# A change to a kernel

A Trainium2 kernel in raw Bass for eight cores. Each change is traced through the code before it is run; then its result is given, and at the end why.

## The inputs

From the reference program:

~~~python
kernel_name = 'mk_prb_d1_jaxref_1024_8ed6ed'
def setup_inputs(seed: int = 0):
    np.random.seed(seed)
    _w = jnp.asarray
    def _L0_attn_setup():
        import jax, jax.numpy as jnp
        import numpy as np
        N_HEADS = 16
        D_MODEL = 1024
        SEQ_LEN = 2048
        BATCH = 4
        key = jax.random.key(seed)
        k1, k2, k3 = jax.random.split(key, 3)
        std = 1.0 / np.sqrt(D_MODEL)
        x = jax.random.normal(k1, (BATCH, SEQ_LEN, D_MODEL), dtype=jnp.float32)
        w_qkv = std * jax.random.normal(k2, (D_MODEL, 3 * D_MODEL), dtype=jnp.float32)
        w_o = std * jax.random.normal(k3, (D_MODEL, D_MODEL), dtype=jnp.float32)
        return {'x': x, 'w_qkv': w_qkv, 'w_o': w_o}
    _L0_attn_in = _L0_attn_setup()
    def _L0_ffn_setup():
        import jax, jax.numpy as jnp
        import numpy as np
        B, T, D, F, E = (2, 1024, 1024, 4096, 8)
        EPS = 1e-06
        key = jax.random.key(seed)
        k = jax.random.split(key, 5)
        scale = 0.02
        return {'x': jax.random.normal(k[0], (B, T, D), dtype=jnp.float32), 'rms_w': jnp.ones((D,), dtype=jnp.float32), 'gate_w': jax.random.normal(k[1], (E, D), dtype=jnp.float32) * scale, 'W1': jax.random.normal(k[2], (E, D, F), dtype=jnp.float32) * scale, 'b1': jnp.zeros((E, F), dtype=jnp.float32), 'W2': jax.random.normal(k[3], (E, F, D), dtype=jnp.float32) * scale, 'b2': jnp.zeros((E, D), dtype=jnp.float32)}
    _L0_ffn_in = _L0_ffn_setup()
    _d = {
        "L0_attn_x": _L0_attn_in["x"],
        "L0_attn_w_qkv": _L0_attn_in["w_qkv"],
        "L0_attn_w_o": _L0_attn_in["w_o"],
        "L0_ffn_rms_w": _L0_ffn_in["rms_w"],
        "L0_ffn_gate_w": _L0_ffn_in["gate_w"],
        "L0_ffn_W1": _L0_ffn_in["W1"],
        "L0_ffn_b1": _L0_ffn_in["b1"],
        "L0_ffn_W2": _L0_ffn_in["W2"],
        "L0_ffn_b2": _L0_ffn_in["b2"],
    }
    _x0 = _d["L0_attn_x"]
    _d["L0_attn_x"] = jax.random.normal(jax.random.fold_in(jax.random.key(seed), 1), (2, 8192, 1024), dtype=_x0.dtype)
    del _x0
    return _d
~~~

## The kernel

This version passes the check below. Parts that the changes do not touch are left out, as marked.

~~~python
import numpy as np
import ml_dtypes
import concourse.bass as bass
import concourse.mybir as mybir
from concourse.bass import IndirectOffsetOnAxis
from concourse.bass_utils import run_bass_kernel_spmd
from contextlib import ExitStack
F32 = mybir.dt.float32
BF16 = mybir.dt.bfloat16
I32 = mybir.dt.int32
AF = mybir.ActivationFunctionType
ALU = mybir.AluOpType
AX = mybir.AxisListType
B, S, D = 2, 8192, 1024
H = 16
FF, NE = 4096, 8
TOWN, NCH = 2048, 16
NG = 16
NPAIR = 8
NB = 23
SC = 1.0 / 32.0
EPS_LN, EPS_RMS = 1e-5, 1e-6
NXR = 6
NXN = 4
NR = 3
NPT = 5
LAG = 3
VS = 66
RTF_J, RTF_B, RTF_P, RTF_E = 0, 128, 128 + 8 * NB, 128 + 8 * NB + 4
RTF_N = RTF_E + 128
ROUTE_STEPS = 13
NC0 = 2
class Unit:
    def __init__(self, p, t, kbs, c0):
        self.p, self.t, self.kbs, self.c0 = p, t, kbs, c0
        self.w = 128 * (4 - c0)
        self.diag = kbs[0] >= 16 * t
        self.first = kbs[0] == 0
        self.last = kbs[-1] == 16 * t + 15
# ... lines 40 to 52 left out
class Slot:
    def __init__(self, u, pv):
        self.u, self.pv, self.items = u, pv, []
class Plan:
    def __init__(self):
        self.units = U = _units()
        n = len(U)
        self.per = per = n // NPAIR
        self.slots = [Slot(None, None) for _ in range(4)]
# ... lines 62 to 66 left out
        u0 = 4
        tend = [u0 + u for u in range(n) if U[u].last]
        def spread(s0, s1, items):
            m = s1 - s0
            for i, it in enumerate(items):
                self.slots[s0 + i * m // len(items)].items.append(it)
        def pieces(p, g):
            return ([("K", p, g, a) for a in range(4)] + [("Q", p, g, 0)]
                    + [("V", p, g, a) for a in range(4)])
# ... lines 76 to 107 left out
        for s in tend[3:-1]:
            a_, b_ = self.slots[s + LAG + 1], self.slots[s + LAG + 2]
            mv = [it for it in b_.items if it[0] in ("K", "Q", "V")]
            b_.items = [it for it in b_.items if it not in mv]
            a_.items += mv
        busy = {s + LAG + k for s in tend for k in (0, 1, 2)}
        g0 = u0 + per + 2
        for ch in range(NCH):
            b = g0 + 15 * ch
            self.slots[b].items.append(("gload", ch))
            free = [s for s in range(b + 5, b + 20) if s not in busy]
            for k in range(4):
                self.slots[free[k]].items.append(("gdve", ch, k))
            self.slots[free[4]].items.append(("Y", 0, ch, 0))
            self.slots[free[4]].items.append(("gst", ch))
            self.slots[free[6]].items.append(("Y", 1, ch, 0))
# ... lines 124 to 131 left out
        self.slots[free[2]].items.append(("gexp",))
        for k in range(ROUTE_STEPS):
            self.slots[free[4 + k]].items.append(("tail",))
        b = free[4 + ROUTE_STEPS] - 20
        for ch in range(NCH):
            self.slots[b + 24 + 4 * ch].items.append(("xload", ch))
        self.last_of = last_of = {"K": 3, "Q": 0, "V": 3, "T": 0, "G": 0, "R": 0, "X": 0, "Y": 0}
        self.bank, self.prev, self.fin = {}, {}, {}
        holder, running, lastbank, end_slot = [None, None], set(), 1, {}
        for si, sl in enumerate(self.slots):
            for it in sl.items:
                if it[0] not in last_of:
                    continue
# ... lines 145 to 152 left out
                    lastbank = k
                    running.add(jb)
                if it[3] == last_of[it[0]]:
                    running.discard(jb)
                    self.fin[jb] = len(self.fin)
                    end_slot[jb] = si
        self.use_last = {}
        for jb in self.fin:
            if jb[0] in ("K", "Q", "V"):
                n_ = self.use(jb[1], jb[2])
                if n_ not in self.use_last or self.fin[jb] > self.fin[self.use_last[n_]]:
                    self.use_last[n_] = jb
        stored = max(i for i, sl in enumerate(self.slots) if ("store", NG - 1) in sl.items)
        for n_ in range(NG, NG * (NPAIR - 1)):
# ... lines 167 to 174 left out
    def use(self, p, g):
        return g if p < 2 else 16 * (p - 1) + g
class Waits:
    def __init__(self, eng):
        self.eng, self.seen = eng, {}
    def wait_ge(self, sem, n):
        if n > self.seen.get(sem.name, 0):
            self.seen[sem.name] = n
            self.eng.wait_ge(sem, n)
def _build():
    nc = bass.Bass("TRN2", target_bir_lowering=False)
    DT = nc.dram_tensor
# ... lines 187 to 192 left out
    w1q = DT("w1q", [NE * 4 * 128, 8 * 1024], F32, kind="ExternalInput").ap()
    w2q = DT("w2q", [NE * 4 * 128, 8 * 1024], F32, kind="ExternalInput").ap()
# ... lines 195 to 200 left out
    NSLOT = NB * 128
# ... lines 202 to 206 left out
    w2qb = DT("w2qb", [NE * 128, 8 * 1024], BF16, kind="Internal").ap()
    w1qb = DT("w1qb", [NE * 4 * 128, 8 * 1024], BF16, kind="Internal").ap()
    P = Plan()
    U = P.units
    def own_rows(ap, ch):
        return ap[512 * ch:512 * ch + 128, :]
    ctx = ExitStack()
    E = ctx.enter_context
    OT = E(nc.sbuf_tensor("OT", [128, NPAIR * TOWN], BF16))
    slot_i = E(nc.sbuf_tensor("msloti", [128, NCH], I32))
    wi32 = E(nc.sbuf_tensor("mwi32", [128, 4 * NB], I32))
    w20i = E(nc.sbuf_tensor("mw20i", [128, NB], I32))
    b1i32 = E(nc.sbuf_tensor("mb1i32", [128, NB], I32))
    b2i32 = E(nc.sbuf_tensor("mb2i32", [128, NB], I32))
    sc16 = E(nc.sbuf_tensor("msc16", [128, NCH], F32))
    pool = E(nc.sbuf_tensor("pool", [128, 53504], BF16))
    cut = [0]
    def carve(n):
        cut[0] += n
        return pool[:, cut[0] - n:cut[0]]
    KT0, VP0 = carve(S), carve(64 * 2 * VS)
    XT = [carve(8 * 512) for i in range(NR)]
    XR = [carve(2 * D).bitcast(F32) for i in range(NXR)]
    XN = [carve(D) for i in range(NXN)]
    WP = [carve(8 * 384) for i in range(2)]
    QT0 = carve(TOWN)
    W1S = [pool[:, q * 8192:(q + 1) * 8192] for q in range(4)]
    W2S = [pool[:, (4 + q) * 8192:(5 + q) * 8192] for q in range(2)]
    YSV = [pool[:, 49152 + i * 2 * D:49152 + (i + 1) * 2 * D].bitcast(F32) for i in range(2)]
    sem = nc.alloc_semaphore
    s_gw1 = [sem(f"s_gw1_{q}") for q in range(4)]
    s_gw2 = [sem(f"s_gw2_{q}") for q in range(4)]
    s_xsc = [sem(f"s_xscatter{i}") for i in range(4)]
    s_cast = sem("s_weight_cast")
    s_cast2 = sem("s_second_layer_cast")
    with ExitStack() as actx:
        Ea = actx.enter_context
        KT = [KT0, Ea(nc.sbuf_tensor("akt1", [128, S], BF16))[:]]
        VP = [VP0, Ea(nc.sbuf_tensor("avp1", [128, 64 * 2 * VS], BF16))[:]]
        QT = [QT0, Ea(nc.sbuf_tensor("aqt1", [128, TOWN], BF16))[:]]
        PT = [Ea(nc.sbuf_tensor(f"apt{i}", [128, 1024], BF16)) for i in range(NPT)]
        OB = [Ea(nc.sbuf_tensor(f"aob{i}", [128, 512], BF16)) for i in range(2)]
        rmsb = Ea(nc.sbuf_tensor("arms", [128, D], F32))
        cap = Ea(nc.sbuf_tensor("acap", [128, 4 * 128], BF16))
        idb = Ea(nc.sbuf_tensor("aid", [128, 128], BF16))
        rtc = Ea(nc.sbuf_tensor("artc", [128, 256], BF16))
        rtf = Ea(nc.sbuf_tensor("artf", [128, RTF_N], F32))
        gf = Ea(nc.sbuf_tensor("agf", [128, 8 * NE], F32))
        ghi = Ea(nc.sbuf_tensor("aghi", [128, 8 * NE], BF16))
        glo = Ea(nc.sbuf_tensor("aglo", [128, 8 * NE], BF16))
        eps5 = Ea(nc.sbuf_tensor("aeps5", [128, 1], F32))
        eps6 = Ea(nc.sbuf_tensor("aeps6", [128, 1], F32))
        bst = [Ea(nc.sbuf_tensor(f"abst{i}", [128, 48], F32)) for i in range(2)]
        mv = Ea(nc.sbuf_tensor("amv", [128, 128], F32))
        lnv = Ea(nc.sbuf_tensor("alnv", [128, 64], F32))
        rstd = Ea(nc.sbuf_tensor("arstd", [128, 64], F32))
        nmr = Ea(nc.sbuf_tensor("anmr", [128, 64], F32))
        msq = Ea(nc.sbuf_tensor("amsq", [128, NCH], F32))
        lnm = Ea(nc.sbuf_tensor("alnm", [128, NCH], F32))
        cc = Ea(nc.sbuf_tensor("acc", [128, NCH], F32))
        rl = Ea(nc.sbuf_tensor("arl", [128, 8], F32))
        Lg = Ea(nc.sbuf_tensor("aL", [128, 128], F32))
        Ld = Ea(nc.sbuf_tensor("aLd", [128, 128], F32))
        eg = Ea(nc.sbuf_tensor("aeg", [128, 128], F32))
        gmx = Ea(nc.sbuf_tensor("agmx", [128, NCH], F32))
        gsum = Ea(nc.sbuf_tensor("agsum", [128, NCH], F32))
        ohb = Ea(nc.sbuf_tensor("aoh", [128, 128], BF16))
        pt2 = Ea(nc.sbuf_tensor("apre", [128, 256], F32))
        off = Ea(nc.sbuf_tensor("aoff", [128, (NCH + 1) * NE], F32))
        t128 = Ea(nc.sbuf_tensor("at128", [128, 128], F32))
        nblk = Ea(nc.sbuf_tensor("anblk", [128, NE], F32))
        first = Ea(nc.sbuf_tensor("afirst", [128, NE], F32))
        base = Ea(nc.sbuf_tensor("abase", [128, NE], F32))
        slotf = Ea(nc.sbuf_tensor("aslotf", [128, NCH], F32))
        tb = Ea(nc.sbuf_tensor("atb", [128, NB * NE], F32))
        ebl = Ea(nc.sbuf_tensor("aebl", [128, NB], F32))
        skip = Ea(nc.sbuf_tensor("askip", [128, NB], F32))
        wif = Ea(nc.sbuf_tensor("awif", [128, 4 * NB], F32))
        w20f = Ea(nc.sbuf_tensor("aw20f", [128, NB], F32))
        bif = Ea(nc.sbuf_tensor("abif", [128, NB], F32))
        ps_s = [Ea(nc.psum_tensor(f"pss{i}", [128, 1024], F32)) for i in range(2)]
        ps_o = [Ea(nc.psum_tensor(f"pso{i}", [128, 512], F32)) for i in range(2)]
        ps_j = [Ea(nc.psum_tensor(f"psj{i}", [128, 512], F32)) for i in range(2)]
        XG = [XR[0], XR[1]]
        X2 = [XR[2], XR[3]]
        HL = [(XN[0], XN[1]), (XN[2], XN[3])]
        HLT = [(XR[4 + i].bitcast(BF16)[:, 0:1024], XR[4 + i].bitcast(BF16)[:, 1024:2048])
               for i in range(2)]
        XSB = [XR[i // 2].bitcast(BF16)[:, (i % 2) * 1024:(i % 2 + 1) * 1024] for i in range(4)]
# ... lines 296 to 301 left out
        s_xn = sem("s_normalised")
        s_xst = [sem(f"s_groups_stored{i}") for i in range(NR)]
# ... lines 304 to 308 left out
        s_zf = sem("s_zero_fill")
        s_qk = sem("s_scores")
        s_exp = sem("s_exp")
        s_msk = sem("s_masked")
        s_pv = sem("s_values")
        s_oev = sem("s_tile_out")
        s_pj = sem("s_job_sums")
        s_pjev = sem("s_job_out")
        s_dv = sem("s_dve_chain")
        s_ac = sem("s_act_chain")
        s_gx = [sem(f"s_gate_x{i}") for i in range(2)]
        s_cc = sem("s_cc")
        s_msq = sem("s_msq")
        s_hl = sem("s_gate_hilo")
        s_hs = [sem(f"s_gate_stored{i}") for i in range(2)]
        s_gd = sem("s_gate_diff")
        s_ge = sem("s_gate_exp")
        s_slot = sem("s_slots_ready")
        s_xch = [sem(f"s_xchunk{i}") for i in range(4)]
        with nc.Block("att") as blk:
            @blk.gpsimd
            def _(g_):
                w = Waits(g_)
                for p in range(2):
                    g_.dma_start(WP[p], wp[p * 128:(p + 1) * 128, :]).then_inc(s_w[p], 16)
                for e in range(NE):
                    w.wait_ge(s_xn, 4 * (2 + e * 14 // NE))
                    g_.dma_start(w2qb[e * 128:(e + 1) * 128, :], w2q[e * 512:e * 512 + 128, :]).then_inc(s_cast2, 16)
                for ci in range(NC0):
                    w.wait_ge(s_pv, 60 + 30 * ci)
                    g_.dma_start(w1qb[ci * 128:(ci + 1) * 128, :], w1q[ci * 128:(ci + 1) * 128, :]
                                 ).then_inc(s_cast, 16)
                for ph in range(1, NPAIR):
                    for p in ((2, 3) if ph == 1 else (ph + 2,)):
                        if p < NPAIR:
                            w.wait_ge(s_pj, P.fin[("V", p - 2, NG - 1)] + 1)
                            g_.dma_start(WP[p % 2], wp[p * 128:(p + 1) * 128, :]).then_inc(s_w[p % 2], 16)
                    if ph == 3:
                        w.wait_ge(s_slot, 1)
                        w.wait_ge(s_zf, 16 * NB)
                        for ch in range(NCH):
                            w.wait_ge(s_xch[ch % 4], 16 * (ch // 4 + 1))
                            g_.indirect_dma_start(
                                xsort_sp[:, :], IndirectOffsetOnAxis(slot_i[:, ch:ch + 1], 0),
                                XSB[ch % 4], None).then_inc(s_xsc[ch % 4], 16)
                    if ph == NPAIR - 1:
                        break
                    n0, n1 = NC0 + (ph - 1) * (32 - NC0) // 6, NC0 + ph * (32 - NC0) // 6
                    for ci in range(n0, n1):
                        w.wait_ge(s_pv, P.per * ph + (ci - n0) * P.per // (n1 - n0))
                        r = ci * 128
                        g_.dma_start(w1qb[r:r + 128, :], w1q[r:r + 128, :]).then_inc(s_cast, 16)
                last_row = g_.to_reg(NE * 512 - 1)
                u7 = P.per * (NPAIR - 1)
                w.wait_ge(s_cast, 16 * 32)
                w.wait_ge(s_cast2, 16 * NE)
                w.wait_ge(s_qk, u7)
                w.wait_ge(s_pv, u7)
                w.wait_ge(s_pj, P.fin[P.use_last[NG * (NPAIR - 1) - 1]] + 1)
                for i in range(4):
                    w.wait_ge(s_xsc[i], 16 * (NCH // 4))
                for q in range(4):
# ... lines 371 to 373 left out
                g_.indirect_dma_start(W2S[0], None, w2qb[:, :], IndirectOffsetOnAxis(w20i[:, 0:1], 0),
                                      bounds_check=g_.to_reg(NE * 128 - 1), oob_is_err=False).then_inc(s_gw2[0], 16)
                g_.indirect_dma_start(W2S[1], None, w2q[:, :], IndirectOffsetOnAxis(wi32[:, NB:NB + 1], 0),
                                      bounds_check=last_row, oob_is_err=False).then_inc(s_gw2[1], 16)
            @blk.sync
            def _(sy):
                w = Waits(sy)
                def load_x(s_):
                    if s_ >= NXR:
                        w.wait_ge(s_xn, s_ - NXR + 1)
                    sy.dma_start(XR[s_ % NXR], x_str[s_ * 128:(s_ + 1) * 128, :]).then_inc(s_x[s_ % NXR], 16)
                for s_ in range(NXR):
                    load_x(s_)
                sy.dma_start(idb[:], id_in).then_inc(s_id, 16)
                for dst, src in ((cap, cap_in), (rtc, rtc_in), (rtf, rtf_in),
                                 (rmsb, rms_bc), (gf, gate_t)):
                    sy.dma_start(dst[:], src).then_inc(s_cst, 16)
                for sl in P.slots:
                    for it in sl.items:
                        if it[0] == "zero":
                            w.wait_ge(s_ini, 1)
                            sy.dma_start(xsort_sp[it[1] * 128:(it[1] + 1) * 128, :],
                                         OT[:, 7 * TOWN:7 * TOWN + D]).then_inc(s_zf, 16)
                        elif it[0] == "prep":
                            s_ = 4 * it[1] + it[2]
                            if s_ + NXR < 4 * NG:
                                load_x(s_ + NXR)
                        elif it[0] == "store":
                            g = it[1]
                            w.wait_ge(s_pjev, P.fin[("X", 0, 4 * g + 3)] + 1)
                            sy.dma_start(xnt_sp[g * 128:(g + 1) * 128, :], XT[g % NR]).then_inc(s_xst[g % NR], 16)
                        elif it[0] == "reread":
                            n_ = it[1]
                            w.wait_ge(s_pj, P.fin[P.use_last[n_ - NR]] + 1)
                            for i in range(NR):
                                w.wait_ge(s_xst[i], 16 * len(range(i, NG, NR)))
                            sy.dma_start(XT[n_ % NR], xnt_sp[(n_ % NG) * 128:(n_ % NG + 1) * 128, :]
                                         ).then_inc(s_rr[n_ % NR], 16)
                        elif it[0] == "gload":
                            ch = it[1]
                            w.wait_ge(s_xn, 4 * NG)
                            if ch >= 2:
                                w.wait_ge(s_hl, ch - 1)
# ... lines 417 to 422 left out
                        elif it[0] == "xload":
                            ch = it[1]
                            w.wait_ge(s_slot, 1)
                            w.wait_ge(s_hs[0], 16 * (NCH // 2))
                            w.wait_ge(s_hs[1], 16 * (NCH // 2))
# ... lines 428 to 431 left out
            def _(t):
                w = Waits(t)
                def scores(u):
                    x = U[u]
                    w.wait_ge(s_exp, u - 1)
                    for g in range(4 * x.t, 4 * x.t + 4):
                        w.wait_ge(s_pjev, P.fin[("Q", x.p, g)] + 1)
                    w.wait_ge(s_pjev, P.fin[("K", x.p, x.kbs[-1] // 4)] + 1)
                    q0 = x.t * 512 + x.c0 * 128
                    for i, kb in enumerate(x.kbs):
                        for h in range(2):
                            ins = t.matmul(ps_s[u % 2][:, h * 512 + i * x.w:h * 512 + (i + 1) * x.w],
                                           KT[x.p % 2][h * 64:(h + 1) * 64, kb * 128:(kb + 1) * 128],
                                           QT[x.p % 2][h * 64:(h + 1) * 64, q0:q0 + x.w],
                                           start=True, stop=True)
                    ins.then_inc(s_qk, 1)
                def values(u):
                    x = U[u]
                    if x.first and u:
                        w.wait_ge(s_oev, P.tile_of[u - 1] + 1)
                    w.wait_ge(s_pjev, P.fin[("V", x.p, x.kbs[-1] // 4)] + 1)
                    if x.diag:
                        w.wait_ge(s_msk, P.mask_at[u])
                    else:
                        w.wait_ge(s_exp, u + 1)
                    for i, kb in enumerate(x.kbs):
                        for h in range(2):
                            for c in range(x.c0, 4):
                                a = h * 512 + i * x.w + (c - x.c0) * 128
                                ins = t.matmul(ps_o[h][:, c * 65:(c + 1) * 65],
                                               PT[u % NPT][:, a:a + 128], VPv[x.p % 2][:, kb, h, 0:65],
                                               start=(x.first and c == 0), stop=(x.last and i == 3 and c == 3),
                                               skip_group_check=True)
                    ins.then_inc(s_pv, 1)
                def group_ready(p, g):
                    n_ = P.use(p, g)
                    if n_ < NG:
                        w.wait_ge(s_pjev, P.fin[("X", 0, 4 * n_ + 3)] + 1)
                    else:
                        w.wait_ge(s_rr[n_ % NR], 16 * len(range(NG + (n_ - NG) % NR, n_ + 1, NR)))
                    return XT[n_ % NR].rearrange("p (c t) -> p c t", c=8)
                def piece(it):
                    kind, p, g, a = it
                    jb = it[:3]
                    ps = ps_j[P.bank[jb]]
                    if a == 0 and P.prev[jb] is not None:
                        w.wait_ge(s_pjev, P.fin[P.prev[jb]] + 1)
                    if kind in ("K", "Q", "V"):
                        w.wait_ge(s_w[p % 2], 16 * (p // 2 + 1))
                        xt = group_ready(p, g)
                        wv = WP[p % 2].rearrange("p (c j) -> p c j", c=8)
                    if kind == "K":
                        for cd in (2 * a, 2 * a + 1):
# ... lines 485 to 499 left out
                    elif kind == "X":
                        w.wait_ge(s_id, 16)
                        w.wait_ge(s_xn, g + 1)
                        for cd in range(8):
                            ins = t.transpose(ps[:].bitcast(BF16)[:, cd * 128:(cd + 1) * 128],
                                              XN[g % NXN][:, cd * 128:(cd + 1) * 128], idb[:])
                    elif kind == "Y":
                        w.wait_ge(s_hl, g + 1)
                        for cd in range(8):
                            ins = t.transpose(ps[:].bitcast(BF16)[:, cd * 128:(cd + 1) * 128],
                                              HL[g % 2][p][:, cd * 128:(cd + 1) * 128], idb[:])
                    elif kind == "G":
                        w.wait_ge(s_pjev, P.fin[("Y", 1, g)] + 1)
                        hiT = HLT[g % 2][0].rearrange("p (c t) -> p c t", c=8)
                        loT = HLT[g % 2][1].rearrange("p (c t) -> p c t", c=8)
                        for cd in range(8):
                            e0 = cd * NE
                            t.matmul(ps[:, 0:NE], hiT[:, cd, :], ghi[:, e0:e0 + NE], start=(cd == 0), stop=False)
                            t.matmul(ps[:, 0:NE], hiT[:, cd, :], glo[:, e0:e0 + NE], start=False, stop=False)
# ... lines 519 to 524 left out
                    if a == P.last_of[kind]:
                        ins.then_inc(s_pj, 1)
                w.wait_ge(s_ini, 2)
                for sl in P.slots:
# ... lines 529 to 536 left out
            def _(s):
                w = Waits(s)
                nac = [0]
                def inv_root(dst, tmp, src, eps):
                    s.activation(tmp, src, AF.Ln, bias=eps[:]).then_inc(s_ac, 1)
                    nac[0] += 1
                    s.wait_ge(s_ac, nac[0])
                    return s.activation(dst, tmp, AF.Exp, scale=-0.5)
                def rstd_group(g):
                    w.wait_ge(s_bn, g + 1)
                    inv_root(rstd[:, 4 * g:4 * g + 4], lnv[:, 4 * g:4 * g + 4], mvv[:, 4 * g:4 * g + 4, 1],
                             eps5).then_inc(s_rstd, 1)
                w.wait_ge(s_ini, 1)
                rstd_group(0)
                for sl in P.slots:
                    if sl.u is not None:
                        u = sl.u
                        x = U[u]
                        w.wait_ge(s_qk, u + 1)
                        w.wait_ge(s_pv, u - NPT + 1)
                        n = len(x.kbs) * x.w
                        s.activation(PT[u % NPT][:].rearrange("p (h q) -> p h q", h=2)[:, :, 0:n],
                                     ps_s[u % 2][:].rearrange("p (h q) -> p h q", h=2)[:, :, 0:n],
                                     AF.Exp, scale=SC).then_inc(s_exp, 1)
                    for it in sl.items:
                        if it[0] == "prep":
# ... lines 563 to 565 left out
                            if s_ >= NXN:
                                w.wait_ge(s_pj, P.fin[("X", 0, s_ - NXN)] + 1)
                            s.activation(XN[s_ % NXN], XR[s_ % NXR], AF.Identity,
                                         bias=nmr[:, s_:s_ + 1], scale=rstd[:, s_:s_ + 1]).then_inc(s_xn, 1)
                            if i == 3 and g + 1 < NG:
                                rstd_group(g + 1)
                        elif it[0] == "gload" and it[1] == 0:
                            w.wait_ge(s_msq, 1)
                            inv_root(cc[:], lnm[:], msq[:], eps6).then_inc(s_cc, 1)
                        elif it[0] == "gexp":
                            w.wait_ge(s_gd, 1)
                            s.activation(eg[:], Ld[:], AF.Exp).then_inc(s_ge, 1)
            @blk.vector
            def _(v):
                w = Waits(v)
                ndv = [0]
                def step(ins):
                    ndv[0] += 1
                    ins.then_inc(s_dv, 1)
                    v.wait_ge(s_dv, ndv[0])
                def stats(g, i):
                    s_ = 4 * g + i
                    w.wait_ge(s_x[s_ % NXR], 16 * (s_ // NXR + 1))
                    b = bst[g % 2]
                    v.bn_stats(b[:, i * 12:i * 12 + 6], XR[s_ % NXR][:, 0:512])
                    ins = v.bn_stats(b[:, i * 12 + 6:i * 12 + 12], XR[s_ % NXR][:, 512:1024])
                    if i == 3:
                        step(ins)
                        for k in range(4):
                            ins = v.bn_aggr(mv[:, 8 * g + 2 * k:8 * g + 2 * k + 2], b[:, k * 12:k * 12 + 12])
                        ins.then_inc(s_bn, 1)
                def job_out(it):
                    kind, p, g = it[:3]
                    jb = it[:3]
                    ps = ps_j[P.bank[jb]]
                    w.wait_ge(s_pj, P.fin[jb] + 1)
                    if kind == "K":
                        ins = v.tensor_copy(KT[p % 2][:, g * 512:(g + 1) * 512], ps[:])
                    elif kind == "Q":
                        ins = v.tensor_copy(QT[p % 2][:, g * 128:(g + 1) * 128], ps[:, 0:128])
                    elif kind == "V":
                        ins = v.tensor_copy(VPv[p % 2][:, 4 * g:4 * g + 4, :, 0:64],
                                            ps[:].rearrange("p (b h j) -> p b h j", b=4, h=2))
                    elif kind == "T":
                        if p == 7:
                            w.wait_ge(s_zf, 16 * NB)
                        ins = v.tensor_copy(OT[:, p * TOWN + g * 512:p * TOWN + (g + 1) * 512], ps[:])
                    elif kind == "X":
                        gx = g // 4
                        if gx >= NR:
                            w.wait_ge(s_pj, P.fin[P.use_last[gx - NR]] + 1)
                            w.wait_ge(s_xst[gx % NR], 16 * (gx // NR))
                        ins = v.tensor_copy(
                            XT[gx % NR].rearrange("p (c t) -> p c t", c=8)[:, :, (g % 4) * 128:(g % 4 + 1) * 128],
                            ps[:].bitcast(BF16).rearrange("p (c t) -> p c t", c=8))
                    elif kind == "Y":
                        if g >= 2:
                            w.wait_ge(s_pj, P.fin[("G", 0, g - 2)] + 1)
                        ins = v.tensor_copy(HLT[g % 2][p], ps[:].bitcast(BF16))
                    elif kind == "G":
                        ins = v.tensor_copy(Lg[:, g * NE:(g + 1) * NE], ps[:, 0:NE])
                    elif kind == "R":
                        ins = v.tensor_copy(pt2[:], ps[:, 0:256])
                    ins.then_inc(s_pjev, 1)
                def mask(u):
                    x = U[u]
                    w.wait_ge(s_exp, u + 1)
                    k = len(x.kbs)
                    r = x.kbs[0] % 4
                    pt = PT[u % NPT][:].rearrange("p (h q) -> p h q", h=2)[:, :, 0:k * x.w]
                    pt = pt.rearrange("p h (k q) -> p h k q", k=k)[:, :, :, 0:128]
                    cp = cap[:, r * 128:(r + k) * 128].rearrange("p (k q) -> p k q", k=k)
                    for h in range(2):
                        ins = v.tensor_tensor(pt[:, h], pt[:, h], cp, ALU.min)
                    ins.then_inc(s_msk, 1)
                def tile_out(i):
                    p, tt = i // 4, i % 4
                    w.wait_ge(s_pv, P.tile_last[i] + 1)
                    if i >= 2:
                        w.wait_ge(s_pj, P.fin[("T", (i - 2) // 4, (i - 2) % 4)] + 1)
                    ov = [ps_o[h][:, 0:260].rearrange("p (c j) -> p c j", c=4) for h in range(2)]
                    v.reciprocal(rl[:, 0:4], ov[0][:, :, 64])
# ... lines 648 to 654 left out
                def gate_chunk(ch, k):
                    xg, x2 = XG[ch % 2], X2[ch % 2]
                    hi, lo = HL[ch % 2]
                    if k == 0:
                        w.wait_ge(s_gx[ch % 2], 16 * (ch // 2 + 1))
                        w.wait_ge(s_cc, 1)
                        if ch >= 2:
                            w.wait_ge(s_pj, P.fin[("Y", 1, ch - 2)] + 1)
                            w.wait_ge(s_hs[ch % 2], 16 * (ch // 2))
                        else:
                            w.wait_ge(s_xn, 4 * NG)
                            w.wait_ge(s_pj, P.fin[("X", 0, 4 * NG - 1)] + 1)
                        step(v.tensor_scalar(xg, xg, mv[:, 8 * ch:8 * ch + 1], rstd[:, 4 * ch:4 * ch + 1],
                                             ALU.subtract, ALU.mult))
# ... lines 669 to 672 left out
                    else:
                        v.scalar_tensor_tensor(lo, hi, -1.0, x2, ALU.mult, ALU.add).then_inc(s_hl, 1)
                def gate_tail():
                    l3 = Lg[:].rearrange("p (c e) -> p c e", e=NE)
                    d3 = Ld[:].rearrange("p (c e) -> p c e", e=NE)
                    c3 = t128[:].rearrange("p (c e) -> p c e", e=NE)
                    v.wait_ge(s_pjev, P.fin[("G", 0, NCH - 1)] + 1)
                    step(v.reduce_max(gmx[:], l3, axis=AX.X))
                    mb = gmx[:].unsqueeze(2).broadcast_to([128, NCH, NE])
                    step(v.tensor_tensor(c3, l3, mb, ALU.is_equal))
                    step(v.tensor_tensor(d3, l3, mb, ALU.subtract))
                    yield
                    step(v.tensor_mul(t128[:], t128[:], rtf[:, RTF_E:RTF_E + 128]))
                    step(v.reduce_max(gmx[:], c3, axis=AX.X))
                    v.tensor_tensor(ohb[:].rearrange("p (c e) -> p c e", e=NE), c3,
                                    gmx[:].unsqueeze(2).broadcast_to([128, NCH, NE]),
                                    ALU.is_equal).then_inc(s_gd, 1)
                    yield
                    w.wait_ge(s_ge, 1)
                    v.wait_ge(s_pjev, P.fin[("R", 0, 0)] + 1)
                    step(v.reduce_sum(gsum[:], eg[:].rearrange("p (c e) -> p c e", e=NE), axis=AX.X))
                    step(v.reciprocal(sc16[:], gsum[:]))
                    step(v.memset(off[:, 0:NE], 0.0))
                    step(v.memset(first[:, 0:1], 0.0))
                    yield
                    for ch in range(NCH):
# ... lines 699 to 739 left out
                    step(v.reduce_sum(slotf[:], t128[:].rearrange("p (c e) -> p c e", e=NE), axis=AX.X))
                    v.tensor_copy(slot_i[:], slotf[:]).then_inc(s_slot, 1)
                tail = gate_tail()
                v.memset(eps5[:], EPS_LN)
# ... lines 744 to 752 left out
                for sl in P.slots:
                    if sl.u is not None and sl.u >= 1 and U[sl.u - 1].diag:
                        mask(sl.u - 1)
                    if sl.u is None and sl.pv == len(U) - LAG:
                        mask(len(U) - 1)
                    for it in sl.items:
                        if it[0] in P.last_of:
                            if it[3] == P.last_of[it[0]]:
                                job_out(it)
                        elif it[0] == "prep":
                            g, i = it[1], it[2]
                            if i == 0:
                                w.wait_ge(s_rstd, g + 1)
                                v.scalar_tensor_tensor(nmr[:, 4 * g:4 * g + 4], mvv[:, 4 * g:4 * g + 4, 0], -1.0,
# ... lines 767 to 796 left out
    with ExitStack() as mctx:
        Em = mctx.enter_context
        w1s = W1S
        w2s = W2S + [Em(nc.sbuf_tensor(f"mw2{i}", [128, 8 * 1024], BF16))[:] for i in range(2, 4)]
        wob = Em(nc.sbuf_tensor("mwo", [128, 8 * D], BF16))
        b1blk = [Em(nc.sbuf_tensor(f"mb1{i}", [128, 32], F32)) for i in range(2)]
        b2blk = [Em(nc.sbuf_tensor(f"mb2{i}", [128, D], F32)) for i in range(2)]
        xsT = [Em(nc.sbuf_tensor(f"mxt{i}", [128, 8 * 128], BF16)) for i in range(2)]
        hsl = [Em(nc.sbuf_tensor(f"mhs{i}", [128, 8 * 128], BF16)) for i in range(4)]
        ysv = YSV
        YG = [w1s[0].bitcast(F32)[:, i * D:(i + 1) * D] for i in range(4)]
        XO = [w1s[1].bitcast(F32)[:, i * D:(i + 1) * D] for i in range(4)]
        OU = [w1s[2].bitcast(F32)[:, i * D:(i + 1) * D] for i in range(4)]
        ps_h = [Em(nc.psum_tensor(f"mph{i}", [128, 512], F32)) for i in range(4)]
        ps_y = Em(nc.psum_tensor("mpy", [128, 1024], F32))
        ps_w = [Em(nc.psum_tensor(f"mpw{i}", [128, 512], F32)) for i in range(2)]
        PW = [ps_w, ps_h[0:2], ps_h[2:4]]
        with nc.Block("moe") as blk:
# ... lines 815 to 818 left out
                def load_xt(b):
                    if b >= 2:
                        sy.wait_ge(s_h, 32 * (b - 1))
                    sy.dma_start_transpose(xsT[b % 2][:].rearrange("p (c t) -> p c t", c=8),
                                           xsort_sp[128 * b:128 * (b + 1), :]).then_inc(s_xt[b % 2], 16)
# ... lines 824 to 842 left out
            @blk.gpsimd
            def _(g_):
                last_row = g_.to_reg(NE * 512 - 1)
                last_row0 = g_.to_reg(NE * 128 - 1)
                for b in range(NB):
                    if b == NB - 3:
                        g_.dma_start(wob[:], w_o_in).then_inc(s_wol, 16)
                    if b >= 2:
                        g_.wait_ge(s_silu, 32 * (b - 1))
                    g_.indirect_dma_start(b1blk[b % 2][:], None, b1r[:, :],
                                          IndirectOffsetOnAxis(b1i32[:, b:b + 1], 0)).then_inc(s_gb1[b % 2], 16)
                    if b >= 2:
                        g_.wait_ge(s_yev, b - 1)
                    g_.indirect_dma_start(b2blk[b % 2][:], None, b2_in[:, :],
                                          IndirectOffsetOnAxis(b2i32[:, b:b + 1], 0)).then_inc(s_gb2[b % 2], 16)
                    for kind, q in ((1, 0), (1, 1), (2, 0), (1, 2), (2, 1), (1, 3), (2, 2), (2, 3)):
# ... lines 859 to 861 left out
                        if kind == 1:
                            if b >= 1:
                                g_.wait_ge(s_h, 32 * (b - 1) + 8 * (q + 1))
                            g_.indirect_dma_start(w1s[q], None, w1qb[:, :], at, bounds_check=last_row,
                                                  oob_is_err=False).then_inc(s_gw1[q], 16)
                        else:
                            if b >= 1:
                                g_.wait_ge(s_w2d, 4 * (b - 1) + q + 1)
                            if q == 0:
                                at = IndirectOffsetOnAxis(w20i[:, b:b + 1], 0)
                            g_.indirect_dma_start(w2s[q], None, (w2q if q else w2qb)[:, :], at,
                                                  bounds_check=last_row if q else last_row0,
                                                  oob_is_err=False).then_inc(s_gw2[q], 16)
                g_.wait_ge(s_h, 32 * NB)
                for i in range(2):
                    g_.wait_ge(s_yst[i], 16 * ((NB + 1 - i) // 2))
# ... lines 878 to 898 left out
                def w2_phase(b, q):
                    t.wait_ge(s_gw2[q], 16 * (b + 1))
                    if q == 0 and b >= 1:
                        t.wait_ge(s_yev, b)
                    for ffc in range(8):
                        t.wait_ge(s_silu, 32 * b + 8 * q + ffc + 1)
                        for dn in range(2):
                            ins = t.matmul(ps_y[:, dn * 512:(dn + 1) * 512],
                                           hsl[q][:, ffc * 128:(ffc + 1) * 128],
                                           w2s[q][:, ffc * 1024 + dn * 512:ffc * 1024 + (dn + 1) * 512],
                                           start=(q == 0 and ffc == 0), stop=(q == 3 and ffc == 7))
                    ins.then_inc(s_w2d, 1)
# ... lines 911 to 932 left out
            def _(s):
                for b in range(NB):
                    s.wait_ge(s_gb1[b % 2], 16 * (b // 2 + 1))
                    for q in range(4):
                        if b >= 1:
                            s.wait_ge(s_w2d, 4 * (b - 1) + q + 1)
                        for ffc in range(8):
                            nh = 32 * b + 8 * q + ffc
                            s.wait_ge(s_h, nh + 1)
                            s.activation(hsl[q][:, ffc * 128:(ffc + 1) * 128], ps_h[nh % 4][:, 0:128], AF.Silu,
                                         bias=b1blk[b % 2][:, q * 8 + ffc:q * 8 + ffc + 1]).then_inc(s_silu, 1)
# ... lines 944 to 951 left out
                def y_plus_x(tc):
                    v.wait_ge(s_yg[tc % 4], 16 * (tc // 4 + 1))
                    v.wait_ge(s_xo[tc % 4], 16 * (tc // 4 + 1))
                    if tc >= 4:
                        v.wait_ge(s_ost[tc % 4], 16 * (tc // 4))
                    v.scalar_tensor_tensor(OU[tc % 4], YG[tc % 4], sc16[:, tc:tc + 1], XO[tc % 4],
                                           ALU.mult, ALU.add).then_inc(s_yx, 1)
# ... lines 959 to 968 left out
_CACHE = {}
def _host_prep(inputs):
# ... lines 971 to 985 left out
    w1q = np.ascontiguousarray(
        w1.reshape(NE, 8, 128, 4, 1024).transpose(0, 3, 2, 1, 4).reshape(NE * 4 * 128, 8 * 1024))
    w2q = np.ascontiguousarray(
        w2.reshape(NE, 4, 8, 128, 1024).transpose(0, 1, 3, 2, 4).reshape(NE * 4 * 128, 8 * 1024))
# ... lines 990 to 993 left out
    rtf[:, RTF_J:RTF_J + 128] = np.tile(128.0 * np.arange(16) + 1.0, 8)[None, :]
    rtf[:, RTF_B:RTF_B + 8 * NB] = np.repeat(np.arange(NB), 8)[None, :]
    rtf[:, RTF_P:RTF_P + 4] = np.arange(128)[:, None] + 128.0 * np.arange(4)[None, :]
    rtf[:, RTF_E:RTF_E + 128] = np.tile(8.0 - np.arange(8), 16)[None, :]
# ... lines 998 to 1015 left out
def kernel(**inputs):
    if "nc" not in _CACHE:
        _CACHE["nc"] = _build()
    nc = _CACHE["nc"]
    in_maps, rows_all = _host_prep(inputs)
    res = run_bass_kernel_spmd(nc, in_maps, core_ids=list(range(8)))
    out = np.empty((B, S, D), dtype=np.float32)
    for c in range(8):
        b_, rows = rows_all[c]
        out[b_].reshape(S, D)[rows] = res.results[c]["out"]
    return out
~~~

## The check

Each version is built for the chip and then run in the instruction-level simulator with its race detector on. The run must end, and the outputs must be finite and agree with the reference within bounds. A version can fail by a data race, a semaphore race, a deadlock, NaN or inf, wrong values, a read of memory that it has not written, or a refusal by the build. The simulator fills memory that was never written with NaN and refuses most reads of bytes that still belong to an earlier tile.

## Change 1, to the kernel above

~~~diff
--- before.py
+++ after.py
@@ -29,7 +29,9 @@
 RTF_J, RTF_B, RTF_P, RTF_E = 0, 128, 128 + 8 * NB, 128 + 8 * NB + 4
 RTF_N = RTF_E + 128
 ROUTE_STEPS = 13
-NC0 = 2
+NXA = 32
+NCAST = 32 + NE
+CAST_FROM = 60
 class Unit:
     def __init__(self, p, t, kbs, c0):
         self.p, self.t, self.kbs, self.c0 = p, t, kbs, c0
@@ -111,10 +113,10 @@
             b_.items = [it for it in b_.items if it not in mv]
             a_.items += mv
         busy = {s + LAG + k for s in tend for k in (0, 1, 2)}
-        g0 = u0 + per + 2
+        g0 = u0 + per + 10
         for ch in range(NCH):
             b = g0 + 15 * ch
-            self.slots[b].items.append(("gload", ch))
+            self.slots[b - 8].items.append(("gload", ch))
             free = [s for s in range(b + 5, b + 20) if s not in busy]
             for k in range(4):
                 self.slots[free[k]].items.append(("gdve", ch, k))
@@ -135,6 +137,10 @@
         b = free[4 + ROUTE_STEPS] - 20
         for ch in range(NCH):
             self.slots[b + 24 + 4 * ch].items.append(("xload", ch))
+            self.slots[b + 29 + 4 * ch].items.append(("scatter", ch))
+        s0, s1 = u0 + CAST_FROM, u0 + per * (NPAIR - 1) - 30
+        for ci in range(NCAST):
+            self.slots[s0 + ci * (s1 - s0) // NCAST].items.append(("cast", ci))
         self.last_of = last_of = {"K": 3, "Q": 0, "V": 3, "T": 0, "G": 0, "R": 0, "X": 0, "Y": 0}
         self.bank, self.prev, self.fin = {}, {}, {}
         holder, running, lastbank, end_slot = [None, None], set(), 1, {}
@@ -156,6 +162,17 @@
                     running.discard(jb)
                     self.fin[jb] = len(self.fin)
                     end_slot[jb] = si
+        for p in range(2, NPAIR):
+            self.slots[end_slot[("V", p - 2, NG - 1)] + 1].items.append(("wload", p))
+        self.act_out = {("X", 0, s_) for s_ in range(NXA)}
+        self.nth, n_v, n_a = {}, 0, 0
+        for jb in self.fin:
+            if jb in self.act_out:
+                n_a += 1
+                self.nth[jb] = n_a
+            else:
+                n_v += 1
+                self.nth[jb] = n_v
         self.use_last = {}
         for jb in self.fin:
             if jb[0] in ("K", "Q", "V"):
@@ -237,8 +254,7 @@
     s_gw1 = [sem(f"s_gw1_{q}") for q in range(4)]
     s_gw2 = [sem(f"s_gw2_{q}") for q in range(4)]
     s_xsc = [sem(f"s_xscatter{i}") for i in range(4)]
-    s_cast = sem("s_weight_cast")
-    s_cast2 = sem("s_second_layer_cast")
+    s_cast = [sem(f"s_weight_cast{i}") for i in range(2)]
     with ExitStack() as actx:
         Ea = actx.enter_context
         KT = [KT0, Ea(nc.sbuf_tensor("akt1", [128, S], BF16))[:]]
@@ -314,6 +330,7 @@
         s_oev = sem("s_tile_out")
         s_pj = sem("s_job_sums")
         s_pjev = sem("s_job_out")
+        s_xev = sem("s_x_out_by_act")
         s_dv = sem("s_dve_chain")
         s_ac = sem("s_act_chain")
         s_gx = [sem(f"s_gate_x{i}") for i in range(2)]
@@ -331,37 +348,36 @@
                 w = Waits(g_)
                 for p in range(2):
                     g_.dma_start(WP[p], wp[p * 128:(p + 1) * 128, :]).then_inc(s_w[p], 16)
-                for e in range(NE):
-                    w.wait_ge(s_xn, 4 * (2 + e * 14 // NE))
-                    g_.dma_start(w2qb[e * 128:(e + 1) * 128, :], w2q[e * 512:e * 512 + 128, :]).then_inc(s_cast2, 16)
-                for ci in range(NC0):
-                    w.wait_ge(s_pv, 60 + 30 * ci)
-                    g_.dma_start(w1qb[ci * 128:(ci + 1) * 128, :], w1q[ci * 128:(ci + 1) * 128, :]
-                                 ).then_inc(s_cast, 16)
-                for ph in range(1, NPAIR):
-                    for p in ((2, 3) if ph == 1 else (ph + 2,)):
-                        if p < NPAIR:
+                for si, sl in enumerate(P.slots):
+                    for it in sl.items:
+                        if it[0] == "wload":
+                            p = it[1]
                             w.wait_ge(s_pj, P.fin[("V", p - 2, NG - 1)] + 1)
                             g_.dma_start(WP[p % 2], wp[p * 128:(p + 1) * 128, :]).then_inc(s_w[p % 2], 16)
-                    if ph == 3:
-                        w.wait_ge(s_slot, 1)
-                        w.wait_ge(s_zf, 16 * NB)
-                        for ch in range(NCH):
+                        elif it[0] == "scatter":
+                            ch = it[1]
+                            w.wait_ge(s_slot, 1)
+                            w.wait_ge(s_zf, 16 * NB)
                             w.wait_ge(s_xch[ch % 4], 16 * (ch // 4 + 1))
                             g_.indirect_dma_start(
                                 xsort_sp[:, :], IndirectOffsetOnAxis(slot_i[:, ch:ch + 1], 0),
                                 XSB[ch % 4], None).then_inc(s_xsc[ch % 4], 16)
-                    if ph == NPAIR - 1:
-                        break
-                    n0, n1 = NC0 + (ph - 1) * (32 - NC0) // 6, NC0 + ph * (32 - NC0) // 6
-                    for ci in range(n0, n1):
-                        w.wait_ge(s_pv, P.per * ph + (ci - n0) * P.per // (n1 - n0))
-                        r = ci * 128
-                        g_.dma_start(w1qb[r:r + 128, :], w1q[r:r + 128, :]).then_inc(s_cast, 16)
+                        elif it[0] == "cast":
+                            ci = it[1]
+                            w.wait_ge(s_pv, sl.pv)
+                            if ci >= 2:
+                                w.wait_ge(s_cast[ci % 2], 16 * (ci // 2))
+                            if ci % 5 == 4:
+                                e = ci // 5
+                                dst, srcw = w2qb[e * 128:(e + 1) * 128, :], w2q[e * 512:e * 512 + 128, :]
+                            else:
+                                r = (ci - ci // 5) * 128
+                                dst, srcw = w1qb[r:r + 128, :], w1q[r:r + 128, :]
+                            g_.dma_start(dst, srcw).then_inc(s_cast[ci % 2], 16)
                 last_row = g_.to_reg(NE * 512 - 1)
                 u7 = P.per * (NPAIR - 1)
-                w.wait_ge(s_cast, 16 * 32)
-                w.wait_ge(s_cast2, 16 * NE)
+                for i in range(2):
+                    w.wait_ge(s_cast[i], 16 * (NCAST // 2))
                 w.wait_ge(s_qk, u7)
                 w.wait_ge(s_pv, u7)
                 w.wait_ge(s_pj, P.fin[P.use_last[NG * (NPAIR - 1) - 1]] + 1)
@@ -400,7 +416,8 @@
                                 load_x(s_ + NXR)
                         elif it[0] == "store":
                             g = it[1]
-                            w.wait_ge(s_pjev, P.fin[("X", 0, 4 * g + 3)] + 1)
+                            for s_ in range(4 * g, 4 * g + 4):
+                                w.wait_ge(s_xev if s_ < NXA else s_pjev, P.nth[("X", 0, s_)])
                             sy.dma_start(xnt_sp[g * 128:(g + 1) * 128, :], XT[g % NR]).then_inc(s_xst[g % NR], 16)
                         elif it[0] == "reread":
                             n_ = it[1]
@@ -435,7 +452,7 @@
                     x = U[u]
                     w.wait_ge(s_exp, u - 1)
                     for g in range(4 * x.t, 4 * x.t + 4):
-                        w.wait_ge(s_pjev, P.fin[("Q", x.p, g)] + 1)
+                        w.wait_ge(s_pjev, P.nth[("Q", x.p, g)])
                     w.wait_ge(s_pjev, P.fin[("K", x.p, x.kbs[-1] // 4)] + 1)
                     q0 = x.t * 512 + x.c0 * 128
                     for i, kb in enumerate(x.kbs):
@@ -466,7 +483,7 @@
                 def group_ready(p, g):
                     n_ = P.use(p, g)
                     if n_ < NG:
-                        w.wait_ge(s_pjev, P.fin[("X", 0, 4 * n_ + 3)] + 1)
+                        w.wait_ge(s_xev if 4 * n_ + 3 < NXA else s_pjev, P.nth[("X", 0, 4 * n_ + 3)])
                     else:
                         w.wait_ge(s_rr[n_ % NR], 16 * len(range(NG + (n_ - NG) % NR, n_ + 1, NR)))
                     return XT[n_ % NR].rearrange("p (c t) -> p c t", c=8)
@@ -475,7 +492,7 @@
                     jb = it[:3]
                     ps = ps_j[P.bank[jb]]
                     if a == 0 and P.prev[jb] is not None:
-                        w.wait_ge(s_pjev, P.fin[P.prev[jb]] + 1)
+                        w.wait_ge(s_xev if P.prev[jb] in P.act_out else s_pjev, P.nth[P.prev[jb]])
                     if kind in ("K", "Q", "V"):
                         w.wait_ge(s_w[p % 2], 16 * (p // 2 + 1))
                         xt = group_ready(p, g)
@@ -509,7 +526,7 @@
                             ins = t.transpose(ps[:].bitcast(BF16)[:, cd * 128:(cd + 1) * 128],
                                               HL[g % 2][p][:, cd * 128:(cd + 1) * 128], idb[:])
                     elif kind == "G":
-                        w.wait_ge(s_pjev, P.fin[("Y", 1, g)] + 1)
+                        w.wait_ge(s_pjev, P.nth[("Y", 1, g)])
                         hiT = HLT[g % 2][0].rearrange("p (c t) -> p c t", c=8)
                         loT = HLT[g % 2][1].rearrange("p (c t) -> p c t", c=8)
                         for cd in range(8):
@@ -569,6 +586,17 @@
                                          bias=nmr[:, s_:s_ + 1], scale=rstd[:, s_:s_ + 1]).then_inc(s_xn, 1)
                             if i == 3 and g + 1 < NG:
                                 rstd_group(g + 1)
+                        elif it[:3] in P.act_out:
+                            s_ = it[2]
+                            g = s_ // 4
+                            w.wait_ge(s_pj, P.fin[it[:3]] + 1)
+                            if g >= NR:
+                                w.wait_ge(s_pj, P.fin[P.use_last[g - NR]] + 1)
+                                w.wait_ge(s_xst[g % NR], 16 * (g // NR))
+                            s.activation(
+                                XT[g % NR].rearrange("p (c t) -> p c t", c=8)[:, :, (s_ % 4) * 128:(s_ % 4 + 1) * 128],
+                                ps_j[P.bank[it[:3]]][:].bitcast(BF16).rearrange("p (c t) -> p c t", c=8),
+                                AF.Identity).then_inc(s_xev, 1)
                         elif it[0] == "gload" and it[1] == 0:
                             w.wait_ge(s_msq, 1)
                             inv_root(cc[:], lnm[:], msq[:], eps6).then_inc(s_cc, 1)
@@ -676,7 +704,7 @@
                     l3 = Lg[:].rearrange("p (c e) -> p c e", e=NE)
                     d3 = Ld[:].rearrange("p (c e) -> p c e", e=NE)
                     c3 = t128[:].rearrange("p (c e) -> p c e", e=NE)
-                    v.wait_ge(s_pjev, P.fin[("G", 0, NCH - 1)] + 1)
+                    v.wait_ge(s_pjev, P.nth[("G", 0, NCH - 1)])
                     step(v.reduce_max(gmx[:], l3, axis=AX.X))
                     mb = gmx[:].unsqueeze(2).broadcast_to([128, NCH, NE])
                     step(v.tensor_tensor(c3, l3, mb, ALU.is_equal))
@@ -689,7 +717,7 @@
                                     ALU.is_equal).then_inc(s_gd, 1)
                     yield
                     w.wait_ge(s_ge, 1)
-                    v.wait_ge(s_pjev, P.fin[("R", 0, 0)] + 1)
+                    v.wait_ge(s_pjev, P.nth[("R", 0, 0)])
                     step(v.reduce_sum(gsum[:], eg[:].rearrange("p (c e) -> p c e", e=NE), axis=AX.X))
                     step(v.reciprocal(sc16[:], gsum[:]))
                     step(v.memset(off[:, 0:NE], 0.0))
@@ -757,7 +785,7 @@
                         mask(len(U) - 1)
                     for it in sl.items:
                         if it[0] in P.last_of:
-                            if it[3] == P.last_of[it[0]]:
+                            if it[3] == P.last_of[it[0]] and it[:3] not in P.act_out:
                                 job_out(it)
                         elif it[0] == "prep":
                             g, i = it[1], it[2]
~~~

### Trace

1. The hunks in order:
   - Constants: `NC0` goes; `NXA = 32`, `NCAST = 40`, `CAST_FROM = 60` arrive.
   - Plan: the gate base moves 8 slots later and `gload` sits at `b - 8`. New items `scatter`, `cast`, `wload` are added. `act_out` (X jobs 0..31) and `nth` (a separate 1-based rank for each evacuating engine) are added.
   - Semaphores: `s_cast` becomes a pair, `s_cast2` goes, `s_xev` is new.
   - GpSimd: one slot-driven loop replaces the phase loop.
   - Sync `store`, PE `scores` (Q line), `group_ready`, `piece` (prev line and G line): waits move to `P.nth` and, for X jobs below 32, to `s_xev`.
   - ScalarE: a new copy of `ps_j` into XT, incrementing `s_xev`.
   - VectorE: two `gate_tail` waits use `nth`; `job_out` is skipped for `act_out`.

2. Casts. For `ci` = 0..3, `r` uses chunk 0..3. `ci` = 4 gives `e` = 0 and `ci` = 5 gives chunk 4. `ci` = 38 gives 38 - 7 = 31 and `ci` = 39 gives `e` = 7. So 32 + 8 distinct chunks are written, 20 on each semaphore. The final wait `16 * (NCAST // 2)` = 320 matches. `if ci >= 2: w.wait_ge(s_cast[ci % 2], 16 * (ci // 2))` keeps one DMA in flight per semaphore: `ci` = 2 waits for 16, `ci` = 39 for 304. The Trainium skill's DMA page warns that two in-flight DMAs sharing a semaphore can meet each other's wait; this line prevents that.

3. GpSimd removed waits. The old cast waits on `s_xn` and `s_pv` were pacing only, since sources and destinations are DRAM buffers that nothing else touches before the gathers. The scatter keeps its waits on `s_slot`, `s_zf` and `s_xch`. `wload` keeps `w.wait_ge(s_pj, P.fin[("V", p - 2, NG - 1)] + 1)`, and `s_pj` is still incremented by PE for every job, so `fin + 1` stays the right count there.

4. New ScalarE copy. It reads a PSUM bank as bf16 and writes SBUF. Narrow reads from PSUM are legal for ScalarE, and `ps_j` is 512 fp32, which gives 1024 bf16 and matches 8 × 128. It waits for the job's sums, then for `use_last[g - NR]` and the store of the group that held that XT buffer. These are the same guards `job_out` has for X. The bank is reused only after `w.wait_ge(s_xev if P.prev[jb] in P.act_out else s_pjev, P.nth[P.prev[jb]])`, which names the right semaphore.

5. Store and `group_ready`. X jobs 0..31 are groups 0..7, so no group is split between the engines. `store` waits for all four ranks on one semaphore. `group_ready` waits for the fourth, with earlier ones done on the same engine's increments. This is consistent.

6. Gate move. `g0 - 8` equals the old `g0`, so chunk 0 loads at the same slot as before and later chunks load 8 slots ahead of their work. The wait `w.wait_ge(s_hl, ch - 1)` still orders reuse of `XG[ch % 2]` behind chunk `ch - 2`. Part of that branch and of `gate_chunk` is left out, so nothing more is claimed.

7. Which `s_pjev` waits are still in the old numbering? `job_out` ends with `ins.then_inc(s_pjev, 1)` and is now skipped for 32 jobs. With N jobs in `fin`, `s_pjev` ends at N - 32. `scores` now has Q by `nth`, but its next line is untouched: `w.wait_ge(s_pjev, P.fin[("K", x.p, x.kbs[-1] // 4)] + 1)`. In `values`, `w.wait_ge(s_pjev, P.fin[("V", x.p, x.kbs[-1] // 4)] + 1)` is also untouched. Each asks for more than the true rank by the number of ScalarE jobs finished earlier: a few for the first groups, 32 once X 31 has finished.

8. Is the excess harmless at the start? Suppose K(0,0) finishes after X 0..3, so `fin` = 4. The wait is for 5 where rank 1 would do. The four Q waits just above it require later VectorE jobs anyway, so this one may pass, depending on the order in the left-out part of `Plan.__init__`. No verdict follows from the first trip.

9. The last trip. Take a unit of pair 7, tile 3, with `kbs[-1] // 4` = 15. PE waits for `s_pjev` ≥ `fin[K(7,15)] + 1`. This can be reached only if `fin[K(7,15)] + 1` ≤ N - 32, that is, if at least 32 jobs finish after K(7,15). The jobs that can follow it are counted here.
   - K, Q, V: the use index of (7,15) is 16·6 + 15 = 111. Its reread waits for the last use of 108, and the rereads of earlier uses on the same queue waited for the uses before that. Only groups 13, 14 and 15 of pair 7 can be open: at most 8 other jobs.
   - T: `KT[p % 2]` is shared by pairs 5 and 7, and `job_out` has no wait of its own against pair 5's scores. So the K pieces of pair 7 must follow those scores in PE order for the passing version to be race-free. Allowing T(5,3) to T(7,3) gives at most 9.
   - Y, G, R: gate chunks are planned at `b` = `g0 + 15 * ch`. A pair has 4·11 + 96 = 140 units (11 diagonal units per tile from the widths 512, 384, 256 and 128, plus 16·(0+1+2+3) full ones). The last `b` is 4 + 140 + 10 + 225 = 379, far before pair 5 ends near slot 844. R is also needed by the routing, which precedes the scatters. None follow.
   - X: all are early.

   The bound is 17, well under 32.

10. The T bound in step 9 leans on the plan's order, of which some lines are left out. Even so, 15 more T jobs would be needed, which would mean T jobs several pairs behind. `tile_out` forbids that: `w.wait_ge(s_pj, P.fin[("T", (i - 2) // 4, (i - 2) % 4)] + 1)` lets T lag by two tiles only. The shortfall stands.

11. Consequence. The semaphore never reaches the value, because every job that increments it is already counted. PE stops inside `scores`; ScalarE then waits on `s_qk`, VectorE on `s_pj` and `s_pv`, and GpSimd on `s_qk` ≥ `u7` or later. Before pair 7, the same excess of up to 32 can already stop PE wherever the needed jobs lie later in PE's own order: PE would have to issue pieces that come after the blocked `scores`. That may happen as early as pair 0. The V wait in `values` has the same defect.

12. Weighing. The extra strictness of these waits cannot create a race, since they only ask for more. The new copies, casts and loads closed on their own lines. One fault is certain on every schedule: two PE waits kept the numbering that includes the 32 jobs moved to ScalarE. The forecast is a hang of PE, with the other engines blocked behind it.

Verdict before the run: it deadlocks (chance of passing: 3 in 100).

### Result

The version deadlocked.

~~~text
DeadlockException: Deadlock detected!
simulate(): machine quiescent with 5 timeline(s) still parked — deadlock:
  Core 0: DVE waits for ACT, ACT waits for PE, PE waits for DVE.
  Core 0: DVE is stuck at I-25935 (EventSemaphore, just before kernel.py:667): s_exp (Sem137) is 133 and must be >= 134. ACT I-22256 (Activation, kernel.py:575) would add 1, but comes 2 instructions after I-22254, where ACT is stuck; 986 more instructions would add to it.
  Core 0: ACT is stuck at I-22254 (EventSemaphore, just before kernel.py:575): s_scores (Sem136) is 133 and must be >= 134. PE I-4528 (Matmult, kernel.py:460) would add 1, but comes 2 instructions after I-4526, where PE is stuck; 986 more instructions would add to it.
  Core 0: PE is stuck at I-4526 (EventSemaphore, just before kernel.py:460): s_job_out (Sem142) is 131 and must be >= 137. DVE I-25963 (TensorCopy, kernel.py:631) would add 1, but comes 28 instructions after I-25935, where DVE is stuck; 365 more instructions would add to it.
  Core 0: SP is stuck at I-469 (EventSemaphore, just before kernel.py:427): s_job_sums (Sem141) is 163 and must be >= 167. PE I-4651 (Matmult, kernel.py:502) would add 1, but comes 125 instructions after I-4526, where PE is stuck; 365 more instructions would add to it.
  Core 0: PL is stuck at I-61 (EventSemaphore, just before kernel.py:376): s_values (Sem139) is 130 and must be >= 146. PE I-4537 (Matmult, kernel.py:478) would add 1, but comes 11 instructions after I-4526, where PE is stuck; 989 more instructions would add to it.
~~~

## Trying a fix

Steps 7 and 10 found this. PE stops in `scores` with `s_job_out` 131 where 137 is asked. SP's line shows `s_job_sums` 163, and 163 - 32 = 131, so every VectorE copy issued so far is counted. The `values` wait needs the same mend.

~~~diff
--- before.py
+++ after.py
@@ -454,5 +454,5 @@
                     for g in range(4 * x.t, 4 * x.t + 4):
                         w.wait_ge(s_pjev, P.nth[("Q", x.p, g)])
-                    w.wait_ge(s_pjev, P.fin[("K", x.p, x.kbs[-1] // 4)] + 1)
+                    w.wait_ge(s_pjev, P.nth[("K", x.p, x.kbs[-1] // 4)])
                     q0 = x.t * 512 + x.c0 * 128
                     for i, kb in enumerate(x.kbs):
@@ -467,5 +467,5 @@
                     if x.first and u:
                         w.wait_ge(s_oev, P.tile_of[u - 1] + 1)
-                    w.wait_ge(s_pjev, P.fin[("V", x.p, x.kbs[-1] // 4)] + 1)
+                    w.wait_ge(s_pjev, P.nth[("V", x.p, x.kbs[-1] // 4)])
                     if x.diag:
                         w.wait_ge(s_msk, P.mask_at[u])
~~~

K and V jobs are never in `P.act_out`, so `P.nth` is the exact count that `s_pjev` has after their copies. Both waits become reachable and still cover the KT and VP writes. The new risk is that the looser counts expose a race that the excess hid, or that a left-out line keeps the old numbering; the early `gload` and the scatters also run for the first time. The printed guards of those close, so a pass is likely. Chance of passing: 88 in 100.

The patched version passed the check.

The pass confirms the renumbering: it cures the fault and gives up no overlap and no part of the change; it was not run on a chip. The V hunk was not run alone. "Steps 7 and 10 found this" is off: step 10 argues about pair 7, and step 11 allowed this earlier stop. "The early `gload`" moved no slot: `b - 8` with `g0` 8 later is the old place.

## Why change 1 failed

The rule comes from the code: a wait value must count the increments of its own semaphore. In the starting kernel VectorE evacuated every job, so `fin + 1` was a job's rank on `s_pjev` and protected these lines. `P.nth` is that rank after the change. The messages close the circle: VectorE's next copy comes after its wait in `mask` for `s_exp`, ScalarE's next exponent waits for `s_scores`, and the scores that would add to it come after PE's wait for 137. A chip would hang too; the Trainium skill's hang page names unsatisfiable semaphore waits as a cause.

The trace in hindsight. The forecast of a deadlock was right, and step 7 decided it.

Step 11 is false on two engines. "GpSimd on `s_qk` ≥ `u7` or later": it stood at a cast's `s_values` wait, 130 of 146. "VectorE on `s_pj` and `s_pv`": it stood in `mask` on `s_exp`, 133 of 134.

Step 9's pair 7 shortfall (17 against 32) was not run: PE stopped at unit 133, inside the 140 units that step 9 gives a pair, a place step 11 had allowed. Step 9 used unit counts from widths with `_units` left out, and step 10 leaned on a plan order that is partly left out.

Step 6 misstates the lead: every `gload` keeps its old slot, and with `gload` at `b - 8` and `gdve` from `b + 5` on, a chunk loads at least 13 slots ahead of its work, not 8. Nothing turned on it.

Step 8's doubt is settled: the early waits passed. The V wait that steps 7 and 11 name was never seen to stop PE; the patched version renumbers it with the K wait.

To carry over. When some jobs' increments move to a second semaphore, list every wait on the first one, point each wait for a moved job at the second, and check that every threshold is the job's rank on the semaphore it names; one left on the old count can ask for increments that come later or never.
